# A change to a kernel

A Trainium2 kernel in Tile for eight cores. Each change is traced through the code before it is run; then its result is given, and at the end why.

## The inputs

From the reference program:

~~~python
kernel_name = 'mk_xattn_seq_d1_seqx_r2_7e8176'
_drawn_inputs = setup_float32
def setup_float32(seed: int=0):
    np.random.seed(seed)
    _w = jnp.asarray
    def _rec_inputs():
        import jax
        import jax.numpy as jnp
        _rk = jax.random.key(0)
        x = -0.000125 + 0.9999 * jax.random.normal(jax.random.fold_in(_rk, 1), (16, 100, 512), jnp.float32)
        _lenS = 100 - jax.random.randint(jax.random.fold_in(_rk, 7), (16,), 0, max(1, 100 // 4) + 1, jnp.int32)
        _lenS2 = 722 - jax.random.randint(jax.random.fold_in(_rk, 8), (16,), 0, max(1, 722 // 4) + 1, jnp.int32)
        _ctx_512P = jax.random.normal(jax.random.fold_in(_rk, 11), (16, 16, 256), jnp.float32)
        _ctx_512c = jax.random.dirichlet(jax.random.fold_in(_rk, 511), 0.3 * jnp.ones((16,), jnp.float32), (16, 722))
        _ctx_512t = jnp.einsum('bsk,bkd->bsd', _ctx_512c, _ctx_512P)
        _ctx_512t = _ctx_512t * jax.lax.rsqrt(jnp.mean(jnp.square(_ctx_512t)) + 1e-12) * 0.953939
        ctx_512 = 0.000227908 + 0.99994 * (_ctx_512t + 0.3 * jax.random.normal(jax.random.fold_in(_rk, 611), (16, 722, 256), jnp.float32))
        return (x, ctx_512)
    x, ctx_512 = _rec_inputs()
    def _L0_xattn_setup():
        import jax, jax.numpy as jnp
        import numpy as np
        B, T, E = (8, 2048, 512)
        M, L = (128, 256)
        EPS = 1e-06
        key = jax.random.key(0)
        ks = jax.random.split(key, 5)
        return {'emb': jax.random.normal(ks[0], (B, T, E), dtype=jnp.float32), 'latent': jax.random.normal(ks[1], (B, M, L), dtype=jnp.float32), 'Wq': jax.random.normal(ks[2], (E, E), dtype=jnp.float32) * (1.0 / np.sqrt(E)), 'bq': jnp.zeros((E,), dtype=jnp.float32), 'Wk': jax.random.normal(ks[3], (L, E), dtype=jnp.float32) * (1.0 / np.sqrt(L)), 'bk': jnp.zeros((E,), dtype=jnp.float32), 'Wv': jax.random.normal(ks[4], (L, E), dtype=jnp.float32) * (1.0 / np.sqrt(L)), 'bv': jnp.zeros((E,), dtype=jnp.float32), 'gamma': jnp.ones((E,), dtype=jnp.float32), 'beta': jnp.zeros((E,), dtype=jnp.float32)}
    _L0_xattn_all = _L0_xattn_setup()
    _L0_xattn_in = {k: v for k, v in _L0_xattn_all.items() if k in ('Wq', 'bq', 'Wk', 'bk', 'Wv', 'bv', 'gamma', 'beta')}
    del _L0_xattn_all
    return {'x': x, 'ctx_512': ctx_512, 'L0_xattn_Wq': _L0_xattn_in['Wq'], 'L0_xattn_bq': _L0_xattn_in['bq'], 'L0_xattn_Wk': _L0_xattn_in['Wk'], 'L0_xattn_bk': _L0_xattn_in['bk'], 'L0_xattn_Wv': _L0_xattn_in['Wv'], 'L0_xattn_bv': _L0_xattn_in['bv'], 'L0_xattn_gamma': _L0_xattn_in['gamma'], 'L0_xattn_beta': _L0_xattn_in['beta']}
def setup_float32(seed=0):
    import zlib
    import numpy as np
    out = dict(_drawn_inputs(seed))
    spreads = {'L0_xattn_bq': (0.0, 0.1),
     'L0_xattn_bk': (0.0, 0.1),
     'L0_xattn_bv': (0.0, 0.1),
     'L0_xattn_gamma': (1.0, 0.2),
     'L0_xattn_beta': (0.0, 0.1)}
    factors = {}
    for name, (base, spread) in spreads.items():
        noise = np.random.default_rng([zlib.crc32(name.encode()), seed]).standard_normal(out[name].shape)
        drawn = base * np.exp(spread * noise) if base else spread * noise
        out[name] = jnp.asarray(drawn.astype(out[name].dtype))
    for name, factor in factors.items():
        out[name] = (out[name] * factor).astype(out[name].dtype)
    return out
def setup_inputs():
    return {k: jnp.asarray(v).astype(jnp.bfloat16) for k, v in setup_float32(0).items()}
~~~

## The kernel

This version passes the check below.

~~~python
import math
from contextlib import ExitStack
import concourse.tile as tile
from concourse import bass, mybir
from concourse.libnrt import PhysicalAddress, logical_to_physical_core_id
from concourse.replica_groups import get_dma_mask_from_physical
FP32 = mybir.dt.float32
BF16 = mybir.dt.bfloat16
AF = mybir.ActivationFunctionType
ALU = mybir.AluOpType
AX = mybir.AxisListType
ET = mybir.EngineType
T, E, L, M, NB = 100, 512, 256, 722, 2
NJ = 6
P = 121
FULL = 120
SCALE = 1.0 / math.sqrt(E)
EPS = 1e-6
def input_shard_spec():
    return {
        "x": (("core_a", "core_b", "hbm"), None, None),
        "ctx_512": (("core_a", "core_b", "hbm"), None, None),
    }
def _phys_of(logical):
    return PhysicalAddress.from_phys(logical_to_physical_core_id(logical))
def kernel(tc: tile.TileContext, ins: dict, outs: list) -> None:
    nc = tc.nc
    with ExitStack() as st:
        _body(nc, tc, ins, outs, st)
def _body(nc, tc, ins, outs, st):
    x, ctx = ins["x"], ins["ctx_512"]
    wq, wk, wv = ins["L0_xattn_Wq"], ins["L0_xattn_Wk"], ins["L0_xattn_Wv"]
    bq, bk, bv = ins["L0_xattn_bq"], ins["L0_xattn_bk"], ins["L0_xattn_bv"]
    gamma, beta = ins["L0_xattn_gamma"], ins["L0_xattn_beta"]
    out = outs[0]
    PS = bass.MemoryType.PSUM
    sb = st.enter_context(tc.tile_pool(name="sb", bufs=1))
    ps_t = st.enter_context(tc.tile_pool(name="ps_t", bufs=2, space=PS))
    ps_a = st.enter_context(tc.tile_pool(name="ps_a", bufs=2, space=PS))
    ps_b = st.enter_context(tc.tile_pool(name="ps_b", bufs=2, space=PS))
    ps_y = st.enter_context(tc.tile_pool(name="ps_y", bufs=2, space=PS))
    x_n = sb.tile([T, NB, E], BF16, name="x_n")
    wq_n = [sb.tile([128, 4, 256], BF16, name=f"wq_n{h}") for h in range(2)]
    wk_n = sb.tile([128, 2, E], BF16, name="wk_n")
    wv_n = sb.tile([128, 2, E], BF16, name="wv_n")
    ctx_n = [sb.tile([128, NJ, L], BF16, name=f"ctx_n{b}") for b in range(NB)]
    bq_c = sb.tile([128, 2, 2], BF16, name="bq_c")
    bk_c = sb.tile([128, 2, 2], BF16, name="bk_c")
    bv_r = sb.tile([128, E], BF16, name="bv_r")
    gam = sb.tile([T, E], BF16, name="gam")
    bet = sb.tile([T, E], BF16, name="bet")
    ident = sb.tile([128, 128], BF16, name="ident")
    ones = sb.tile([128, 512], BF16, name="ones")
    inv128 = sb.tile([128, 128], BF16, name="inv128")
    ninvE = sb.tile([128, 1], BF16, name="ninvE")
    epst = sb.tile([128, 1], FP32, name="epst")
    junk = sb.tile([128, E], BF16, name="junk")
    o_bf = [sb.tile([T, E], BF16, name=f"o_bf{b}") for b in range(NB)]
    gath = [sb.tile([T, 8, E], BF16, name=f"gath{b}") for b in range(NB)]
    coll = st.enter_context(tc.collective(replica_groups=[list(range(8))], shared_outs=[g[:] for g in gath], sems=2 * NB))
    with tc.manual_schedule():
        nc.scalar.dma_start(out=bq_c[:], in_=bq[:].rearrange("(h p i) -> p h i", h=2, i=2))
        nc.sync.dma_start(out=x_n[:], in_=x.rearrange("b t e -> t b e"))
        nc.vector.memset(ones[:], 1.0)
        nc.gpsimd.memset(ident[:], 0.0)
        nc.gpsimd.affine_select(out=ident[:], in_=ident[:], compare_op=ALU.not_equal, fill=1.0,
                                base=0, pattern=[[-1, 128]], channel_multiplier=1)
        nc.vector.memset(inv128[:], 1.0 / 128)
        nc.vector.memset(ninvE[:], -1.0 / E)
        nc.vector.memset(epst[:], EPS)
        for b in range(NB):
            nc.vector.memset(ctx_n[b][96:128, 2:NJ, :], 0.0)
        nc.gpsimd.memset(bv_r[:], 0.0)
        nc.sync.dma_start(out=wk_n[:], in_=wk.rearrange("(c p) f -> p c f", p=128))
        nc.scalar.dma_start(out=bk_c[:], in_=bk[:].rearrange("(h p i) -> p h i", h=2, i=2))
        nc.scalar.preload_act_table_set("natural_log_exp_and_others")
        for h in range(2):
            nc.sync.dma_start(out=wq_n[h][:], in_=wq[:, 256 * h:256 * (h + 1)].rearrange("(k p) f -> p k f", p=128))
        def load_ctx(b):
            nc.sync.dma_start(out=ctx_n[b][0:FULL, :, :],
                              in_=ctx[b, 0:FULL * NJ, :].rearrange("(p j) l -> p j l", j=NJ))
        def load_ctx_rest(b, eng):
            eng.dma_start(out=ctx_n[b][FULL:P, 0:2, :],
                          in_=ctx[b, FULL * NJ:M, :].rearrange("(p j) l -> p j l", p=1))
        load_ctx(0)
        load_ctx_rest(0, nc.gpsimd)
        load_ctx_rest(1, nc.gpsimd)
        nc.sync.dma_start(out=wv_n[:], in_=wv.rearrange("(c p) f -> p c f", p=128))
        load_ctx(1)
        nc.gpsimd.dma_start(out=bv_r[0:1, :], in_=bv[:].rearrange("(o f) -> o f", o=1))
        nc.sync.dma_start(out=gam[:], in_=gamma[:].partition_broadcast(T))
        nc.sync.dma_start(out=bet[:], in_=beta[:].partition_broadcast(T))
        wu = ps_y.tile([128, 512], FP32, name="y")
        for i in range(5):
            nc.tensor.matmul(wu[:], ones[:, :128], ones[:], start=(i == 0), stop=(i == 4))
        xT = sb.tile([128, 4, NB, T], BF16, name="xT")
        for b in range(NB):
            pt = ps_t.tile([128, 4, T], BF16, name="pt")
            for k in range(4):
                nc.tensor.transpose(pt[:, k, :], x_n[:, b, k * 128:(k + 1) * 128], ident[:T, :T])
            nc.vector.tensor_copy(xT[:, :, b, :], pt[:])
        wkT = sb.tile([128, 4, 2, 128], BF16, name="wkT")
        for l in range(2):
            pt = ps_t.tile([128, 4, 128], BF16, name="pt")
            for c in range(4):
                h, i = divmod(c, 2)
                nc.tensor.transpose(pt[:, c, :], wk_n[:, l, 256 * h + i:256 * (h + 1):2], ident[:])
            if l == 0:
                nc.vector.tensor_copy(wkT[:, :, l, :], pt[:])
            else:
                nc.scalar.copy(wkT[:, :, l, :], pt[:])
        nm = ps_a.tile([T, NB], FP32, name="pa")
        for b in range(NB):
            for k in range(4):
                nc.tensor.matmul(nm[:, b:b + 1], xT[:, k, b, :], ninvE[:], start=(k == 0), stop=(k == 3))
        x_c = sb.tile([T, NB, E], BF16, name="x_c")
        nms = sb.tile([T, NB], FP32, name="nms")
        nc.vector.tensor_copy(nms[:], nm[:])
        for b in range(NB):
            nc.vector.tensor_scalar(x_c[:, b, :], x_n[:, b, :], nms[:, b:b + 1], None, ALU.add)
        qT = sb.tile([128, 4, NB * T], BF16, name="qT")
        for c in range(4):
            h, i = divmod(c, 2)
            pool = ps_a if h == 0 else ps_b
            pm = pool.tile([128, NB * T], FP32, name="pa" if h == 0 else "pb")
            for k in range(4):
                nc.tensor.matmul(pm[:], wq_n[h][:, k, i::2], xT[:, k, :, :], start=(k == 0), stop=(k == 3))
            if i == 0:
                nc.vector.tensor_scalar(qT[:, c, :], pm[:], bq_c[:, h, i:i + 1], None, ALU.add)
            else:
                nc.scalar.activation(qT[:, c, :], pm[:], AF.Identity, bias=bq_c[:, h, i:i + 1])
        qpT = sb.tile([128, 2, NB * T], BF16, name="qpT")
        cb = sb.tile([128, NB * T], BF16, name="cb")
        pq = ps_a.tile([128, 2, NB * T], FP32, name="pa")
        pc = ps_a.tile([128, NB * T], FP32, name="pa")
        for c in range(4):
            for l in range(2):
                nc.tensor.matmul(pq[:, l, :], wkT[:, c, l, :], qT[:, c, :], start=(c == 0 and l == 0), stop=(c == 3 and l == 1))
        for c in range(4):
            h, i = divmod(c, 2)
            nc.tensor.matmul(pc[:], bk_c[:, h, i:i + 1].to_broadcast([128, 128]), qT[:, c, :],
                             start=(c == 0), stop=(c == 3))
        nc.scalar.mul(qpT[:], pq[:], SCALE)
        nc.vector.tensor_scalar(cb[:], pc[:], SCALE, None, ALU.mult)
        cT = [sb.tile([128, 2, NJ, P], BF16, name=f"cT{b}") for b in range(NB)]
        w = [sb.tile([P, NJ, T], BF16, name=f"w{b}") for b in range(NB)]
        wn = [sb.tile([P, NJ, T], BF16, name=f"wn{b}") for b in range(NB)]
        nmx = [sb.tile([P, NJ], FP32, name=f"nmx{b}") for b in range(NB)]
        sm = [sb.tile([P, NJ], FP32, name=f"sm{b}") for b in range(NB)]
        rs = [sb.tile([P, NJ], FP32, name=f"rs{b}") for b in range(NB)]
        wcT = [sb.tile([128, 3, T], BF16, name=f"wcT{b}") for b in range(NB)]
        ss = [sb.tile([T, 1], FP32, name=f"ss{b}") for b in range(NB)]
        lnv = [sb.tile([T, 1], FP32, name=f"lnv{b}") for b in range(NB)]
        rstd = [sb.tile([T, 1], FP32, name=f"rstd{b}") for b in range(NB)]
        yg = [sb.tile([T, E], BF16, name=f"yg{b}") for b in range(NB)]
        ys = [None] * NB
        pws = [None] * NB
        scs = {}
        def ctx_T(b):
            for l in range(2):
                pt = ps_t.tile([128, NJ, 122], BF16, name="pt")
                for j in range(NJ):
                    nc.tensor.transpose(pt[:, j, :P], ctx_n[b][:P, j, l * 128:(l + 1) * 128], ident[:P, :P])
                if l == 0:
                    nc.vector.tensor_copy(cT[b][:, l, :, :], pt[:, :, :P])
                else:
                    nc.scalar.copy(cT[b][:, l, :, :], pt[:, :, :P])
        def scores(b, h):
            sc = ps_b.tile([P, 3, T], FP32, name="pb")
            scs[b, h] = sc
            tsl = slice(b * T, (b + 1) * T)
            for i in range(3):
                for l in range(2):
                    nc.tensor.matmul(sc[:, i, :], cT[b][:, l, 3 * h + i, :], qpT[:, l, tsl],
                                     start=(i == 0 and l == 0), stop=False)
            nc.tensor.matmul(sc[:], inv128[:, :P], cb[:, tsl].unsqueeze(1).to_broadcast([128, 3, T]),
                             start=False, stop=True)
        def smax(b, h):
            nc.vector.tensor_reduce(nmx[b][:, 3 * h:3 * h + 3], scs[b, h][:], AX.X, ALU.max, negate=True)
        def sexp(b, h):
            for i in range(3):
                j = 3 * h + i
                nc.scalar.activation(w[b][:, j, :], scs[b, h][:, i, :], AF.Exp, bias=nmx[b][:, j:j + 1],
                                     accum_out=sm[b][:, j:j + 1])
        def snorm(b, h):
            hs = slice(3 * h, 3 * h + 3)
            nc.vector.reciprocal(rs[b][:, hs], sm[b][:, hs])
            nc.vector.tensor_tensor(wn[b][:, hs, :], w[b][:, hs, :], rs[b][:, hs].unsqueeze(2).to_broadcast([P, 3, T]), ALU.mult)
        def wctx(b, h):
            if h == 0:
                pws[b] = ps_a.tile([128, 3, T], FP32, name="pa")
            for i in range(3):
                j = 3 * h + i
                k = P if j < 2 else FULL
                for l in range(3):
                    lhs = ctx_n[b][:k, j, l * 128:(l + 1) * 128] if l < 2 else ones[:k, :128]
                    nc.tensor.matmul(pws[b][:, l, :], lhs, wn[b][:k, j, :], start=(j == 0 and l == 0), stop=(j == NJ - 1 and l == 2))
        def y_res(b):
            ys[b] = ps_y.tile([T, E], FP32, name="y")
            nc.tensor.matmul(ys[b][:], ident[:T, :T], x_c[:, b, :], start=True, stop=False)
        def y_val(b):
            nc.vector.tensor_copy(wcT[b][:], pws[b][:])
            for l in range(2):
                nc.tensor.matmul(ys[b][:], wcT[b][:, l, :], wv_c[:, l, :], start=False, stop=False)
            nc.tensor.matmul(ys[b][:], wcT[b][:, 2, :], bv_c[:], start=False, stop=True)
        def ln(b):
            nc.scalar.activation(junk[:T], ys[b][:], AF.Square, scale=1.0 / math.sqrt(E), accum_out=ss[b][:])
            nc.vector.tensor_tensor(yg[b][:], ys[b][:], gam[:], ALU.mult)
            nc.scalar.activation(lnv[b][:], ss[b][:], AF.Ln, bias=epst[:T])
            nc.scalar.activation(rstd[b][:], lnv[b][:], AF.Exp, scale=-0.5)
            nc.vector.scalar_tensor_tensor(o_bf[b][:], yg[b][:], rstd[b][:], bet[:], ALU.mult, ALU.add)
        ctx_T(0)
        scores(0, 0)
        smax(0, 0)
        scores(0, 1)
        wvs = sb.tile([128, 2], FP32, name="wvs")
        wv_c = sb.tile([128, 2, E], BF16, name="wv_c")
        bvs = sb.tile([128, 1], FP32, name="bvs")
        bv_c = sb.tile([128, E], BF16, name="bv_c")
        sexp(0, 0)
        smax(0, 1)
        nc.vector.tensor_reduce(wvs[:], wv_n[:], AX.X, ALU.add)
        nc.vector.tensor_scalar(wvs[:], wvs[:], -1.0 / E, None, ALU.mult)
        sexp(0, 1)
        y_res(0)
        y_res(1)
        snorm(0, 0)
        ctx_T(1)
        wctx(0, 0)
        scores(1, 0)
        for c in range(2):
            nc.vector.tensor_scalar(wv_c[:, c, :], wv_n[:, c, :], wvs[:, c:c + 1], None, ALU.add)
        snorm(0, 1)
        wctx(0, 1)
        smax(1, 0)
        sexp(1, 0)
        scores(1, 1)
        nc.scalar.activation(junk[:], bv_r[:], AF.Copy, scale=-1.0 / E, accum_out=bvs[:])
        nc.vector.tensor_scalar(bv_c[:], bv_r[:], bvs[:], None, ALU.add)
        y_val(0)
        smax(1, 1)
        sexp(1, 1)
        snorm(1, 0)
        ln(0)
        wctx(1, 0)
        snorm(1, 1)
        wctx(1, 1)
        y_val(1)
        ln(1)
    out_v = out[:, :, :].rearrange("(r b) t e -> b t r e", b=NB)
    for arm in tc.SwitchCoreId([ET.Pool, ET.SP], n=128):
        rank = arm.logical % 8
        pa = [_phys_of(arm.logical - rank + r) for r in range(8)]
        if rank == 0:
            coll.wait_entry_barrier(synchronizes=[])
            n = [bin(get_dma_mask_from_physical(p.phys, arm.pa.phys)).count("1") for p in pa]
            for b in range(NB):
                nc.sync.dma_start(out=out_v[b, :, 0, :], in_=o_bf[b][:])
                for g in range(2):
                    lo, hi = (1, 4) if g == 0 else (4, 8)
                    coll.wait_inc(coll.sems[2 * b + g], sum(n[lo:hi]), acquire=[gath[b][:, lo:hi, :]])
                    nc.sync.dma_start(out=out_v[b, :, lo:hi, :], in_=gath[b][:, lo:hi, :])
        else:
            g = 0 if rank < 4 else 1
            for b in range(NB):
                coll.remote_dma(gath[b][:, rank, :], o_bf[b][:], remote_sem=coll.sems[2 * b + g],
                                pid=pa[0].pnc, routing_id=pa[0].rid,
                                dma_engine_mask=get_dma_mask_from_physical(arm.pa.phys, pa[0].phys))
~~~

## The check

Each version is built for the chip and then run in the instruction-level simulator with its race detector on. The run must end, and the outputs must be finite and agree with the reference within bounds. A version can fail by a data race, a semaphore race, a deadlock, NaN or inf, wrong values, a read of memory that it has not written, or a refusal by the build. The simulator fills memory that was never written with NaN and refuses most reads of bytes that still belong to an earlier tile. Tile gives a tile its slot at its first write; tiles of one tag take their slots in the order in which the code first writes them, while other ready work may be reordered; a deadlock over slots is found when the kernel is built.

## Change 1, to the kernel above

~~~diff
--- before.py
+++ after.py
@@ -34,6 +34,7 @@
     gamma, beta = ins["L0_xattn_gamma"], ins["L0_xattn_beta"]
     out = outs[0]
     PS = bass.MemoryType.PSUM
+    H = E // 2
     sb = st.enter_context(tc.tile_pool(name="sb", bufs=1))
     ps_t = st.enter_context(tc.tile_pool(name="ps_t", bufs=2, space=PS))
     ps_a = st.enter_context(tc.tile_pool(name="ps_a", bufs=2, space=PS))
@@ -50,14 +51,13 @@
     gam = sb.tile([T, E], BF16, name="gam")
     bet = sb.tile([T, E], BF16, name="bet")
     ident = sb.tile([128, 128], BF16, name="ident")
-    ones = sb.tile([128, 512], BF16, name="ones")
+    ones = sb.tile([128, 128], BF16, name="ones")
     inv128 = sb.tile([128, 128], BF16, name="inv128")
-    ninvE = sb.tile([128, 1], BF16, name="ninvE")
     epst = sb.tile([128, 1], FP32, name="epst")
     junk = sb.tile([128, E], BF16, name="junk")
     o_bf = [sb.tile([T, E], BF16, name=f"o_bf{b}") for b in range(NB)]
     gath = [sb.tile([T, 8, E], BF16, name=f"gath{b}") for b in range(NB)]
-    coll = st.enter_context(tc.collective(replica_groups=[list(range(8))], shared_outs=[g[:] for g in gath], sems=2 * NB))
+    coll = st.enter_context(tc.collective(replica_groups=[list(range(8))], shared_outs=[g[:] for g in gath], sems=6))
     with tc.manual_schedule():
         nc.scalar.dma_start(out=bq_c[:], in_=bq[:].rearrange("(h p i) -> p h i", h=2, i=2))
         nc.sync.dma_start(out=x_n[:], in_=x.rearrange("b t e -> t b e"))
@@ -66,11 +66,10 @@
         nc.gpsimd.affine_select(out=ident[:], in_=ident[:], compare_op=ALU.not_equal, fill=1.0,
                                 base=0, pattern=[[-1, 128]], channel_multiplier=1)
         nc.vector.memset(inv128[:], 1.0 / 128)
-        nc.vector.memset(ninvE[:], -1.0 / E)
         nc.vector.memset(epst[:], EPS)
         for b in range(NB):
             nc.vector.memset(ctx_n[b][96:128, 2:NJ, :], 0.0)
-        nc.gpsimd.memset(bv_r[:], 0.0)
+        nc.vector.memset(bv_r[:], 0.0)
         nc.sync.dma_start(out=wk_n[:], in_=wk.rearrange("(c p) f -> p c f", p=128))
         nc.scalar.dma_start(out=bk_c[:], in_=bk[:].rearrange("(h p i) -> p h i", h=2, i=2))
         nc.scalar.preload_act_table_set("natural_log_exp_and_others")
@@ -91,14 +90,23 @@
         nc.sync.dma_start(out=gam[:], in_=gamma[:].partition_broadcast(T))
         nc.sync.dma_start(out=bet[:], in_=beta[:].partition_broadcast(T))
         wu = ps_y.tile([128, 512], FP32, name="y")
-        for i in range(5):
-            nc.tensor.matmul(wu[:], ones[:, :128], ones[:], start=(i == 0), stop=(i == 4))
+        def warm(n):
+            for i in range(n):
+                nc.tensor.matmul(wu[:].rearrange("p (a b) -> p a b", b=128), ones[:],
+                                 ones[:].unsqueeze(1).to_broadcast([128, 4, 128]), start=True, stop=True)
+        warm(5)
         xT = sb.tile([128, 4, NB, T], BF16, name="xT")
+        nms = sb.tile([T, NB], FP32, name="nms")
+        x_c = sb.tile([T, NB, E], BF16, name="x_c")
         for b in range(NB):
             pt = ps_t.tile([128, 4, T], BF16, name="pt")
             for k in range(4):
                 nc.tensor.transpose(pt[:, k, :], x_n[:, b, k * 128:(k + 1) * 128], ident[:T, :T])
             nc.vector.tensor_copy(xT[:, :, b, :], pt[:])
+            nc.scalar.activation(junk[:T], x_n[:, b, :], AF.Copy, scale=-1.0 / E, accum_out=nms[:, b:b + 1])
+        for b in range(NB):
+            nc.gpsimd.tensor_scalar(x_c[:, b, :], x_n[:, b, :], nms[:, b:b + 1], None, ALU.add)
+        warm(1)
         wkT = sb.tile([128, 4, 2, 128], BF16, name="wkT")
         for l in range(2):
             pt = ps_t.tile([128, 4, 128], BF16, name="pt")
@@ -109,39 +117,18 @@
                 nc.vector.tensor_copy(wkT[:, :, l, :], pt[:])
             else:
                 nc.scalar.copy(wkT[:, :, l, :], pt[:])
-        nm = ps_a.tile([T, NB], FP32, name="pa")
-        for b in range(NB):
-            for k in range(4):
-                nc.tensor.matmul(nm[:, b:b + 1], xT[:, k, b, :], ninvE[:], start=(k == 0), stop=(k == 3))
-        x_c = sb.tile([T, NB, E], BF16, name="x_c")
-        nms = sb.tile([T, NB], FP32, name="nms")
-        nc.vector.tensor_copy(nms[:], nm[:])
-        for b in range(NB):
-            nc.vector.tensor_scalar(x_c[:, b, :], x_n[:, b, :], nms[:, b:b + 1], None, ALU.add)
         qT = sb.tile([128, 4, NB * T], BF16, name="qT")
-        for c in range(4):
+        pms = {}
+        def q_mm(c):
             h, i = divmod(c, 2)
             pool = ps_a if h == 0 else ps_b
-            pm = pool.tile([128, NB * T], FP32, name="pa" if h == 0 else "pb")
+            pms[c] = pool.tile([128, NB * T], FP32, name="pa" if h == 0 else "pb")
             for k in range(4):
-                nc.tensor.matmul(pm[:], wq_n[h][:, k, i::2], xT[:, k, :, :], start=(k == 0), stop=(k == 3))
+                nc.tensor.matmul(pms[c][:], wq_n[h][:, k, i::2], xT[:, k, :, :], start=(k == 0), stop=(k == 3))
             if i == 0:
-                nc.vector.tensor_scalar(qT[:, c, :], pm[:], bq_c[:, h, i:i + 1], None, ALU.add)
+                nc.vector.tensor_scalar(qT[:, c, :], pms[c][:], bq_c[:, h, i:i + 1], None, ALU.add)
             else:
-                nc.scalar.activation(qT[:, c, :], pm[:], AF.Identity, bias=bq_c[:, h, i:i + 1])
-        qpT = sb.tile([128, 2, NB * T], BF16, name="qpT")
-        cb = sb.tile([128, NB * T], BF16, name="cb")
-        pq = ps_a.tile([128, 2, NB * T], FP32, name="pa")
-        pc = ps_a.tile([128, NB * T], FP32, name="pa")
-        for c in range(4):
-            for l in range(2):
-                nc.tensor.matmul(pq[:, l, :], wkT[:, c, l, :], qT[:, c, :], start=(c == 0 and l == 0), stop=(c == 3 and l == 1))
-        for c in range(4):
-            h, i = divmod(c, 2)
-            nc.tensor.matmul(pc[:], bk_c[:, h, i:i + 1].to_broadcast([128, 128]), qT[:, c, :],
-                             start=(c == 0), stop=(c == 3))
-        nc.scalar.mul(qpT[:], pq[:], SCALE)
-        nc.vector.tensor_scalar(cb[:], pc[:], SCALE, None, ALU.mult)
+                nc.scalar.activation(qT[:, c, :], pms[c][:], AF.Identity, bias=bq_c[:, h, i:i + 1])
         cT = [sb.tile([128, 2, NJ, P], BF16, name=f"cT{b}") for b in range(NB)]
         w = [sb.tile([P, NJ, T], BF16, name=f"w{b}") for b in range(NB)]
         wn = [sb.tile([P, NJ, T], BF16, name=f"wn{b}") for b in range(NB)]
@@ -149,22 +136,20 @@
         sm = [sb.tile([P, NJ], FP32, name=f"sm{b}") for b in range(NB)]
         rs = [sb.tile([P, NJ], FP32, name=f"rs{b}") for b in range(NB)]
         wcT = [sb.tile([128, 3, T], BF16, name=f"wcT{b}") for b in range(NB)]
-        ss = [sb.tile([T, 1], FP32, name=f"ss{b}") for b in range(NB)]
+        ss = [sb.tile([T, 2], FP32, name=f"ss{b}") for b in range(NB)]
+        sse = [sb.tile([T, 1], FP32, name=f"sse{b}") for b in range(NB)]
         lnv = [sb.tile([T, 1], FP32, name=f"lnv{b}") for b in range(NB)]
         rstd = [sb.tile([T, 1], FP32, name=f"rstd{b}") for b in range(NB)]
         yg = [sb.tile([T, E], BF16, name=f"yg{b}") for b in range(NB)]
-        ys = [None] * NB
-        pws = [None] * NB
-        scs = {}
-        def ctx_T(b):
-            for l in range(2):
-                pt = ps_t.tile([128, NJ, 122], BF16, name="pt")
-                for j in range(NJ):
-                    nc.tensor.transpose(pt[:, j, :P], ctx_n[b][:P, j, l * 128:(l + 1) * 128], ident[:P, :P])
-                if l == 0:
-                    nc.vector.tensor_copy(cT[b][:, l, :, :], pt[:, :, :P])
-                else:
-                    nc.scalar.copy(cT[b][:, l, :, :], pt[:, :, :P])
+        ys, pws, scs = {}, {}, {}
+        def ctx_T(b, l, eng):
+            pt = ps_t.tile([128, NJ, 122], BF16, name="pt")
+            for j in range(NJ):
+                nc.tensor.transpose(pt[:, j, :P], ctx_n[b][:P, j, l * 128:(l + 1) * 128], ident[:P, :P])
+            if eng is nc.scalar:
+                nc.scalar.copy(cT[b][:, l, :, :], pt[:, :, :P])
+            else:
+                eng.tensor_copy(cT[b][:, l, :, :], pt[:, :, :P])
         def scores(b, h):
             sc = ps_b.tile([P, 3, T], FP32, name="pb")
             scs[b, h] = sc
@@ -182,87 +167,136 @@
                 j = 3 * h + i
                 nc.scalar.activation(w[b][:, j, :], scs[b, h][:, i, :], AF.Exp, bias=nmx[b][:, j:j + 1],
                                      accum_out=sm[b][:, j:j + 1])
-        def snorm(b, h):
+        def snorm(b, h, eng):
             hs = slice(3 * h, 3 * h + 3)
             nc.vector.reciprocal(rs[b][:, hs], sm[b][:, hs])
-            nc.vector.tensor_tensor(wn[b][:, hs, :], w[b][:, hs, :], rs[b][:, hs].unsqueeze(2).to_broadcast([P, 3, T]), ALU.mult)
+            if eng is nc.vector:
+                for j in range(3 * h, 3 * h + 3):
+                    nc.vector.tensor_scalar(wn[b][:, j, :], w[b][:, j, :], rs[b][:, j:j + 1], None, ALU.mult)
+            else:
+                eng.tensor_tensor(wn[b][:, hs, :], w[b][:, hs, :], rs[b][:, hs].unsqueeze(2).to_broadcast([P, 3, T]),
+                                  ALU.mult)
         def wctx(b, h):
             if h == 0:
-                pws[b] = ps_a.tile([128, 3, T], FP32, name="pa")
+                pws[b, 0] = ps_a.tile([128, T], FP32, name="pa")
+                pws[b, 1] = ps_a.tile([128, 2, T], FP32, name="pa")
             for i in range(3):
                 j = 3 * h + i
                 k = P if j < 2 else FULL
-                for l in range(3):
+                for l in (1, 2, 0):
                     lhs = ctx_n[b][:k, j, l * 128:(l + 1) * 128] if l < 2 else ones[:k, :128]
-                    nc.tensor.matmul(pws[b][:, l, :], lhs, wn[b][:k, j, :], start=(j == 0 and l == 0), stop=(j == NJ - 1 and l == 2))
+                    dst = pws[b, 0][:] if l == 0 else pws[b, 1][:, l - 1, :]
+                    nc.tensor.matmul(dst, lhs, wn[b][:k, j, :], start=(j == 0 and l < 2), stop=(j == NJ - 1 and l != 1))
         def y_res(b):
-            ys[b] = ps_y.tile([T, E], FP32, name="y")
-            nc.tensor.matmul(ys[b][:], ident[:T, :T], x_c[:, b, :], start=True, stop=False)
+            for e in range(2):
+                ys[b, e] = (ps_y if b == 0 else ps_t).tile([T, E], FP32, name="y" if b == 0 else "pt")
+                nc.tensor.matmul(ys[b, e][:, :H], ident[:T, :T], x_c[:, b, e * H:(e + 1) * H], start=True, stop=False)
         def y_val(b):
-            nc.vector.tensor_copy(wcT[b][:], pws[b][:])
-            for l in range(2):
-                nc.tensor.matmul(ys[b][:], wcT[b][:, l, :], wv_c[:, l, :], start=False, stop=False)
-            nc.tensor.matmul(ys[b][:], wcT[b][:, 2, :], bv_c[:], start=False, stop=True)
-        def ln(b):
-            nc.scalar.activation(junk[:T], ys[b][:], AF.Square, scale=1.0 / math.sqrt(E), accum_out=ss[b][:])
-            nc.vector.tensor_tensor(yg[b][:], ys[b][:], gam[:], ALU.mult)
-            nc.scalar.activation(lnv[b][:], ss[b][:], AF.Ln, bias=epst[:T])
+            nc.vector.tensor_copy(wcT[b][:, 0, :], pws[b, 0][:])
+            nc.scalar.copy(wcT[b][:, 1:3, :], pws[b, 1][:])
+            for e in range(2):
+                es = slice(e * H, (e + 1) * H)
+                for l in range(2):
+                    nc.tensor.matmul(ys[b, e][:, :H], wcT[b][:, l, :], wv_c[:, l, es], start=False, stop=False)
+                nc.tensor.matmul(ys[b, e][:, :H], wcT[b][:, 2, :], bv_c[:, es], start=False, stop=True)
+        def sq(b, e):
+            nc.scalar.activation(junk[:T, :H], ys[b, e][:, :H], AF.Square, scale=1.0 / math.sqrt(E),
+                                 accum_out=ss[b][:, e:e + 1])
+        def ygm(b, e):
+            nc.vector.tensor_tensor(yg[b][:, e * H:(e + 1) * H], ys[b, e][:, :H], gam[:, e * H:(e + 1) * H], ALU.mult)
+        def ln_stat(b):
+            sq(b, 0)
+            nc.scalar.activation(sse[b][:], ss[b][:, 0:1], AF.Identity, bias=epst[:T])
+            ygm(b, 0)
+            sq(b, 1)
+            nc.scalar.activation(lnv[b][:], ss[b][:, 1:2], AF.Ln, bias=sse[b][:])
             nc.scalar.activation(rstd[b][:], lnv[b][:], AF.Exp, scale=-0.5)
-            nc.vector.scalar_tensor_tensor(o_bf[b][:], yg[b][:], rstd[b][:], bet[:], ALU.mult, ALU.add)
-        ctx_T(0)
-        scores(0, 0)
-        smax(0, 0)
-        scores(0, 1)
+            ygm(b, 1)
+        def ln_out(b):
+            for e in range(2):
+                es = slice(e * H, (e + 1) * H)
+                nc.vector.scalar_tensor_tensor(o_bf[b][:, es], yg[b][:, es], rstd[b][:], bet[:, es], ALU.mult, ALU.add)
+        qpT = sb.tile([128, 2, NB * T], BF16, name="qpT")
+        cb = sb.tile([128, NB * T], BF16, name="cb")
         wvs = sb.tile([128, 2], FP32, name="wvs")
         wv_c = sb.tile([128, 2, E], BF16, name="wv_c")
         bvs = sb.tile([128, 1], FP32, name="bvs")
         bv_c = sb.tile([128, E], BF16, name="bv_c")
+        q_mm(0)
+        q_mm(1)
+        q_mm(2)
+        q_mm(3)
+        pq = [ps_a.tile([128, NB * T], FP32, name="pa") for l in range(2)]
+        def qp_mm(c):
+            for l in range(2):
+                nc.tensor.matmul(pq[l][:], wkT[:, c, l, :], qT[:, c, :], start=(c == 0), stop=(c == 3))
+        qp_mm(0)
+        qp_mm(1)
+        ctx_T(0, 0, nc.vector)
+        qp_mm(2)
+        qp_mm(3)
+        nc.vector.tensor_scalar(qpT[:, 0, :], pq[0][:], SCALE, None, ALU.mult)
+        nc.scalar.mul(qpT[:, 1, :], pq[1][:], SCALE)
+        ctx_T(0, 1, nc.scalar)
+        pc = ps_y.tile([128, NB * T], FP32, name="y")
+        for c in range(4):
+            h, i = divmod(c, 2)
+            nc.tensor.matmul(pc[:], bk_c[:, h, i:i + 1].to_broadcast([128, 128]), qT[:, c, :],
+                             start=(c == 0), stop=(c == 3))
+        nc.vector.tensor_scalar(cb[:], pc[:], SCALE, None, ALU.mult)
+        for c in range(2):
+            nc.gpsimd.tensor_scalar(wv_c[:, c, :], wv_n[:, c, :], -1.0 / E, None, ALU.mult, ALU.add, accum_out=wvs[:, c:c + 1])
+            nc.gpsimd.tensor_scalar(wv_c[:, c, :], wv_n[:, c, :], wvs[:, c:c + 1], None, ALU.add)
+        nc.gpsimd.tensor_scalar(bv_c[:], bv_r[:], -1.0 / E, None, ALU.mult, ALU.add, accum_out=bvs[:])
+        nc.gpsimd.tensor_scalar(bv_c[:], bv_r[:], bvs[:], None, ALU.add)
+        scores(0, 0)
+        smax(0, 0)
         sexp(0, 0)
+        scores(0, 1)
         smax(0, 1)
-        nc.vector.tensor_reduce(wvs[:], wv_n[:], AX.X, ALU.add)
-        nc.vector.tensor_scalar(wvs[:], wvs[:], -1.0 / E, None, ALU.mult)
+        ctx_T(1, 0, nc.vector)
         sexp(0, 1)
+        ctx_T(1, 1, nc.vector)
         y_res(0)
-        y_res(1)
-        snorm(0, 0)
-        ctx_T(1)
-        wctx(0, 0)
+        snorm(0, 0, nc.gpsimd)
         scores(1, 0)
-        for c in range(2):
-            nc.vector.tensor_scalar(wv_c[:, c, :], wv_n[:, c, :], wvs[:, c:c + 1], None, ALU.add)
-        snorm(0, 1)
-        wctx(0, 1)
         smax(1, 0)
         sexp(1, 0)
+        wctx(0, 0)
         scores(1, 1)
-        nc.scalar.activation(junk[:], bv_r[:], AF.Copy, scale=-1.0 / E, accum_out=bvs[:])
-        nc.vector.tensor_scalar(bv_c[:], bv_r[:], bvs[:], None, ALU.add)
+        smax(1, 1)
+        snorm(0, 1, nc.gpsimd)
+        sexp(1, 1)
+        wctx(0, 1)
+        y_res(1)
+        snorm(1, 0, nc.gpsimd)
+        wctx_b1 = lambda h: wctx(1, h)
         y_val(0)
-        smax(1, 1)
-        sexp(1, 1)
-        snorm(1, 0)
-        ln(0)
-        wctx(1, 0)
-        snorm(1, 1)
-        wctx(1, 1)
+        wctx_b1(0)
+        ln_stat(0)
+        snorm(1, 1, nc.vector)
+        wctx_b1(1)
         y_val(1)
-        ln(1)
+        ln_out(0)
+        ln_stat(1)
+        ln_out(1)
     out_v = out[:, :, :].rearrange("(r b) t e -> b t r e", b=NB)
+    pieces = [(0, slice(0, E)), (1, slice(0, H)), (1, slice(H, E))]
     for arm in tc.SwitchCoreId([ET.Pool, ET.SP], n=128):
         rank = arm.logical % 8
         pa = [_phys_of(arm.logical - rank + r) for r in range(8)]
         if rank == 0:
             coll.wait_entry_barrier(synchronizes=[])
             n = [bin(get_dma_mask_from_physical(p.phys, arm.pa.phys)).count("1") for p in pa]
-            for b in range(NB):
-                nc.sync.dma_start(out=out_v[b, :, 0, :], in_=o_bf[b][:])
+            for i, (b, es) in enumerate(pieces):
+                nc.sync.dma_start(out=out_v[b, :, 0, es], in_=o_bf[b][:, es])
                 for g in range(2):
                     lo, hi = (1, 4) if g == 0 else (4, 8)
-                    coll.wait_inc(coll.sems[2 * b + g], sum(n[lo:hi]), acquire=[gath[b][:, lo:hi, :]])
-                    nc.sync.dma_start(out=out_v[b, :, lo:hi, :], in_=gath[b][:, lo:hi, :])
+                    coll.wait_inc(coll.sems[2 * i + g], sum(n[lo:hi]), acquire=[gath[b][:, lo:hi, es]])
+                    nc.sync.dma_start(out=out_v[b, :, lo:hi, es], in_=gath[b][:, lo:hi, es])
         else:
             g = 0 if rank < 4 else 1
-            for b in range(NB):
-                coll.remote_dma(gath[b][:, rank, :], o_bf[b][:], remote_sem=coll.sems[2 * b + g],
+            for i, (b, es) in enumerate(pieces):
+                coll.remote_dma(gath[b][:, rank, es], o_bf[b][:, es], remote_sem=coll.sems[2 * i + g],
                                 pid=pa[0].pnc, routing_id=pa[0].rid,
                                 dma_engine_mask=get_dma_mask_from_physical(arm.pa.phys, pa[0].phys))
~~~

### Trace

1. The hunks in order.
- `H = 256` is added, `ones` shrinks to [128,128], `ninvE` goes, and `sems` goes from 4 to 6.
- The `bv_r` memset moves from the Pool queue to Vector.
- `warm(n)` writes `wu` (tag "y") with a broadcast moving operand, five times and then once more.
- `nms` now comes from a ScalarE Copy with `accum_out`; `x_c` is made on GpSimd.
- `q_mm`, `qp_mm` and `ctx_T` are split up; `pq` becomes two "pa" tiles, and `pc` moves to tag "y".
- `pws` becomes two "pa" tiles, and `ys` two half-filled tiles per b: tag "y" for b=0, tag "pt" for b=1.
- `snorm` gets an engine argument, and LN works on halves with `ss` [T,2] and the new `sse`.
- `wv_c` and `bv_c` are made on GpSimd with `accum_out`.
- The send loop runs over three `pieces`.

2. `ones` and `warm`. The output `wu[:].rearrange("p (a b) -> p a b", b=128)` is [128,4,128], 512 fp32, one bank. The moving operand is 128 columns repeated 4 times, also 512. The later reader `ones[:k, :128]` stays within 128 columns. No remaining line names `ninvE`. The memset of `ones` precedes the first use.

3. Banks: four pools × 2 slots = 8 banks. The "pt" tag grows from 6·122·2 = 1464 B to 100-partition tiles of 2048 B per partition, still one bank. PSUM is full but not exceeded.

4. Tag "y": first writes are `wu`, `pc`, `ys[0,0]`, `ys[0,1]`. `wu` is last written by `warm(1)`, before `pc`. `ys[0,0]` needs the slot of `wu`, free after that matmul. `ys[0,1]` needs the slot of `pc`, whose reader `cb[:]` is issued on Vector before `smax(0, 0)`. PE reaches `y_res(0)` after `scores(0,1)`, which itself needs `cb`. No cycle here.

5. Tag "pt": x b=0, x b=1, wkT 0, wkT 1, ctx(0,0), ctx(0,1), ctx(1,0), ctx(1,1), `ys[1,0]`, `ys[1,1]`. The last two wait for the Vector copies of ctx(1,*), which stand behind `smax(0, 1)` and need only PE work already issued. `y_res(1)` is after all of that on PE. No later "pt" tile waits for `ys[1,*]`.

6. Tag "pa": pms 0, pms 1, `pq[0]`, `pq[1]`, then the `pws` pairs. `pws[b,1]` is first written before `pws[b,0]` because l runs (1, 2, 0); does that upset slots? Each pair takes both slots whichever goes first, and `pq` is drained by Vector and ScalarE before `scores(0,0)`. For b=1, `wctx_b1(0)` needs both `pws[0,*]` copies, and `y_val(0)` issues them ahead of it. Those copies need `wctx(0,1)`, earlier on PE. Closed.

7. Tag "pb": pms 2, pms 3, sc00, sc01, sc10, sc11. sc10 waits for `sexp(0,0)`; sc11 waits for `sexp(0,1)`. Both are on ScalarE before anything that needs sc10. On ScalarE the order sexp00, sexp01, sexp10, sexp11, then the `wcT` copy waits on `wctx(0,1)`. That needs `snorm(0,1)`: Vector's reciprocal after `smax(1,1)`, then Pool. `smax(1,1)` needs `scores(1,1)`, which PE issues before `wctx(0,1)`. The chain is acyclic.

8. Accumulation bits. In `wctx`, `start=(j == 0 and l < 2)`: at j=0 l=1 clears the bank of `pws[b,1]`; l=2 has no start, so its clear columns are overwritten; l=0 clears its own bank. At j=1..5 all add. At j=5 `stop` is set for l=2 and l=0, closing both banks. The Trainium skill's PSUM page states that `first_mm` clears the whole bank's bits, and one start per bank keeps to that. `pq[0]` and `pq[1]` have a bank each, so the `start` at c=0 for l=1 cannot clear l=0. `ys[b,e]` starts in `y_res` and nothing else starts there before `y_val`.

9. Never-written bytes: `ys` columns 256..511 are never written; are they read? `sq` and `ygm` read `[:, :H]` only. `ss` columns 0 and 1 are written by `sq(b,0)` and `sq(b,1)` before `sse` and `lnv` read them. `bv_r` rows 1..127 hold the Vector memset's zeros; the Pool-queue DMA of row 0 overlaps it, so the tile dependency orders them.

10. Values. `nms` is the fp32 sum of x·(−1/512), minus the mean. `sse = ss0 + eps` and `Ln(ss1 + sse)` give the same variance plus eps. `wvs` becomes the sum of wv·(−1/512) when `ALU.add` is the reduction of `accum_out`; the second instruction overwrites the scratch in `wv_c` with wv + wvs. `bv_c` row 0 is bv minus its mean, other rows 0. `wcT[:,0]` and `wcT[:,1:3]` cover all three l.

11. Engines. GpSimd's new operands (`x_n`, `nms`, `w`, `rs`, `wv_n`, `bv_r` and their outputs) are all SBUF, so the rule against PSUM is kept. Does GpSimd's `tensor_scalar` take `accum_out`? The Trainium skill does not say; the accumulators are fp32, and no printed line refuses them. Same-partition reads follow those writes, and tile dependencies supply the waits. `ctx_T` gets only Vector or ScalarE.

12. Two engines reading one bank: `sq` on ScalarE and `ygm` on Vector read `ys[b,e]`. The bank-level tracker orders such a pair, in manual order too, since semaphores remain generated. Splitting into two banks lets halves overlap without sharing.

13. Sends. i=0: sems 0, 1 for b=0; i=1: sems 2, 3 for columns 0..255 of b=1; i=2: sems 4, 5 for 256..511. The highest index is 5 of 6. On each, g=0 waits for ranks 1..3 and g=1 for 4..7, with the mask counts those ranks use. Each semaphore serves one piece, so no other piece's increment can meet the wait. While rank 0 reads the first half, the second half may land, in other bytes. The output stores of the three pieces cover every column once, and every send reads finished `o_bf` columns.

14. Weighing: no slot cycle, stale read or wrong flag emerged. The riskiest new access is the reuse of "pt" banks by `ys[1,e]`, closed by the Vector copies of `ctx_T(1,*)` ahead of `y_res(1)`. What stays open is the builder's acceptance of `accum_out` on GpSimd. The forecast is a pass, with a refusal as the main alternative.

Verdict before the run: it passes the check (chance of passing: 73 in 100).

### Result

The version was refused by the build.

~~~text
AssertionError: tensor_scalar on nc.gpsimd: accum_out (TensorScalarCacheReduce) is a Vector-engine-only form (neuron-cc: NCC_IBIR766); use nc.vector.tensor_scalar
~~~

## Trying a fix

The message names `tensor_scalar` on `nc.gpsimd` with `accum_out`, and calls that form Vector-only. Step 11 asks about this form and lets it through; the build refuses it. The change wrote it at two printed places: in the `wv_c` loop, with `accum_out=wvs[:, c:c + 1]`, and for `bv_c`, with `accum_out=bvs[:]`. The other `nc.gpsimd.tensor_scalar` lines carry no accumulator. A repair can supply the row sums times -1/E in `wvs` and `bvs` from an engine that accumulates, before GpSimd adds them. The message offers Vector. ScalarE serves too, in the Copy form with `scale=-1.0 / E` that the first version used for `bvs` and the change uses for `nms`. That form is proven here, takes `junk` as scratch, and leaves the additions on GpSimd as intended.

~~~diff
--- before.py
+++ after.py
@@ -246,7 +246,7 @@
         nc.vector.tensor_scalar(cb[:], pc[:], SCALE, None, ALU.mult)
         for c in range(2):
-            nc.gpsimd.tensor_scalar(wv_c[:, c, :], wv_n[:, c, :], -1.0 / E, None, ALU.mult, ALU.add, accum_out=wvs[:, c:c + 1])
+            nc.scalar.activation(junk[:], wv_n[:, c, :], AF.Copy, scale=-1.0 / E, accum_out=wvs[:, c:c + 1])
             nc.gpsimd.tensor_scalar(wv_c[:, c, :], wv_n[:, c, :], wvs[:, c:c + 1], None, ALU.add)
-        nc.gpsimd.tensor_scalar(bv_c[:], bv_r[:], -1.0 / E, None, ALU.mult, ALU.add, accum_out=bvs[:])
+        nc.scalar.activation(junk[:], bv_r[:], AF.Copy, scale=-1.0 / E, accum_out=bvs[:])
         nc.gpsimd.tensor_scalar(bv_c[:], bv_r[:], bvs[:], None, ALU.add)
         scores(0, 0)
~~~

No accumulator remains on GpSimd. The three ScalarE sums wait only for the loads of `wv_n` and `bv_r`, ahead of `sexp(0, 0)`, and GpSimd's additions wait for them, so no cycle arises. `junk` is written only by ScalarE and never read. The tiles and PSUM slots stay as they were. The refusal came early in the build, so a second fault may be hidden in the half-width tiles, the reused slots or the sends. A pass is likelier. Chance of passing: 77 in 100.

The patched version passed the check.

The run confirms that the refusal is cured and that the whole patched version passes; it was not run on a chip. What it gives up is that these three row sums stay on GpSimd: ScalarE takes them before `sexp(0, 0)`. "wait only for the loads" is too narrow, since the `bv_r` sum also reads rows 1 to 127 from the Vector memset. That the refusal "came early in the build" is shown by no printed line.

## Why change 1 failed

The rule comes from the builder's message: the accumulating form of `tensor_scalar` exists on Vector alone, while GpSimd keeps the plain form, as for `x_c`. Shapes, memory and ordering play no part. Before the change, `nc.vector.tensor_reduce` took the sums of `wv_n` and a ScalarE activation that of `bv_r`, so the form never met GpSimd.

On a chip. The build refuses this version, so no program exists and nothing reaches a chip.

The trace in hindsight. Step 11 went wrong. It asked the right question, "Does GpSimd's `tensor_scalar` take `accum_out`?", then let it rest on "no printed line refuses them" and on the accumulators being fp32. Absence of a refusal was taken as legality.

Printed evidence leaned the other way. Every `accum_out` in the earlier kernel sits on `nc.scalar.activation`. The Trainium skill's advanced-details page lists the per-partition accumulator for a fused tensor-scalar and reduce under the Vector engine. That made GpSimd the doubtful engine.

Step 14 named this open point as the main alternative, yet still forecast a pass at 73. The refusal could not test the slot orders, accumulation flags and semaphore indices of steps 3 to 8 and 13. The patched version leaves those lines as they were, and it passed.

To carry over. When a change puts a `tensor_scalar` with `accum_out` on `nc.gpsimd`, check that this exact form exists there: the builder accepts it on Vector only, although GpSimd takes the plain form.
